# A change to a kernel

A Trainium2 kernel in raw Bass. Each change is traced through the code before it is run; then its result is given, and at the end why.

## The inputs

From the reference program:

~~~python
kernel_name = 'mk_decoder_preln_d2_seqx_r8_5553f2'
~~~

The reference program's inputs, by name, type and shape:

~~~text
x: float32 [16, 128, 128]
ctx_768: float32 [16, 128, 96]
L0_attn_w_qkv: float32 [128, 384]
L0_attn_w_out: float32 [128, 128]
L0_attn_b_out: float32 [128]
L0_xattn_Wq: float32 [128, 128]
L0_xattn_bq: float32 [128]
L0_xattn_Wk: float32 [96, 128]
L0_xattn_bk: float32 [128]
L0_xattn_Wv: float32 [96, 128]
L0_xattn_bv: float32 [128]
L0_xattn_Wo: float32 [128, 128]
L0_xattn_bo: float32 [128]
L0_ffn_Wg: float32 [128, 8]
L0_ffn_bg: float32 [8]
L0_ffn_W1: float32 [8, 128, 512]
L0_ffn_b1: float32 [8, 512]
L0_ffn_W2: float32 [8, 512, 128]
L0_ffn_b2: float32 [8, 128]
L1_attn_Wq: float32 [128, 1024]
L1_attn_Wkv: float32 [128, 2048]
L1_attn_Wo: float32 [1024, 128]
L1_xattn_Wv: float32 [64, 128]
L1_xattn_bv: float32 [64]
L1_xattn_Wt: float32 [64, 96]
L1_xattn_bt: float32 [64]
L1_ffn_w_gate: float32 [352, 128]
L1_ffn_w_up: float32 [352, 128]
L1_ffn_w_down: float32 [128, 352]
~~~

## The kernel

This version passes the check below. Parts that the changes do not touch are left out, as marked.

~~~python
from contextlib import ExitStack
import concourse.bass as bass
from concourse import mybir
F32 = mybir.dt.float32
F32R = mybir.dt.float32r
BF16 = mybir.dt.bfloat16
ALU = mybir.AluOpType
ACT = mybir.ActivationFunctionType
AX = mybir.AxisListType
B = 16
S = 128
D = 128
C = 96
E = 8
H = 16
HD = D // H
NG = 4
SCALE0 = float(HD) ** -0.5
CLAMP = 10000.0
BIG = float(2 ** 100)
EPS_LN = 1e-5
def wait(eng, sem, t, per=1, plus=0):
    value = per * t + plus
    if isinstance(value, int) and value <= 0:
        return
    eng.wait_ge(sem, value)
# ... lines 27 to 35 left out
def valid(t, count):
    return not isinstance(t, int) or 0 <= t < count
# ... lines 38 to 58 left out
def load_block(nc, M, d):
    with ExitStack() as ctx:
        s = semaphores(nc, "load", "x consts cleared stats aggr mv")
        with nc.Block() as block:
# ... lines 63 to 69 left out
            def _(act):
                act.dma_start(M.ident[:, :], d["ident"]).then_inc(s["consts"], 16)
                act.dma_start(M.signs[:, :], d["signs"]).then_inc(s["consts"], 16)
                act.wait_ge(s["consts"], 32)
# ... lines 74 to 87 stand in the diff
                with dve.Fori(0, B) as t:
                    wait(dve, s["aggr"], t)
                    nc.vector.bn_stats(M.stats[:, :], M.x[:, t, :]).then_inc(s["stats"], 1)
                    wait(dve, s["stats"], t, plus=1)
# ... lines 92 to 96 left out
def scales_block(nc, M, tag):
    with ExitStack() as ctx:
        s = semaphores(nc, tag, "var root done")
        with nc.Block() as block:
            @block.vector
            def _(dve):
                nc.vector.tensor_scalar(M.rstd[:, :, 0], M.mv[:, :, 1], EPS_LN, None, ALU.add).then_inc(s["var"], 1)
                dve.wait_ge(s["root"], 1)
                nc.vector.reciprocal(M.rstd[:, :, 0], M.root[:, :]).then_inc(s["done"], 1)
                dve.wait_ge(s["done"], 1)
# ... lines 107 to 109 left out
                nc.scalar.activation(M.root[:, :], M.rstd[:, :, 0], ACT.Sqrt).then_inc(s["root"], 1)
def layer0_attention(nc, M, d, tag, cross):
    with ExitStack() as ctx:
        sb = lambda n, shape, dt=F32: ctx.enter_context(nc.sbuf_tensor(f"{tag}_{n}", shape, dt))
        s = semaphores(nc, tag, """weights masks xn xt_ps xt q_ps q_hi qx qxx k_ps k_hi kx kxx v_ps v_exp
            smax_ps maxed m_clip mt_ps mt mt_hi mt_lo row st_ps probs weighted pv rden o_norm y_ps x_done stats aggr mv
            cload ct_ps ct lt_hi lt_lo lt lrow l_ps clipped""")
        KC = C + 1 if cross else D
        wq = sb("wq", [D, NG, 128])
        wk = sb("wk", [KC, NG, 128])
# ... lines 120 to 126 stand in the diff
        qx = [sb(f"qx{p}", [128, NG, S], F32R) for p in range(2)]
        kx = [sb(f"kx{p}", [128, NG, S], F32R) for p in range(2)]
        row = [sb(f"row{p}", [128, H * S], F32R) for p in range(2)]
        side = sb("side", [128, S], F32R)
        sidef = sb("sidef", [128, S])
        upper = sb("upper", [128, NG * S], BF16)
# ... lines 133 to 146 stand in the diff
        kv = ct if cross else xt
        ROW = 0 if cross else S - 1
        with nc.Block() as block:
            @block.sync
            def _(sp):
                sp.dma_start(wq[:, :, :], d[tag + "_wq"]).then_inc(s["weights"], 16)
                sp.dma_start(wk[:, :, :], d[tag + "_wk"]).then_inc(s["weights"], 16)
                sp.dma_start(wv[:, :], d[tag + "_wv"]).then_inc(s["weights"], 16)
# ... lines 155 to 161 stand in the diff
                    sp.dma_start(upperf[:, :], d["causal_upper"]).then_inc(s["weights"], 16)
                def load_context(t):
                    wait(sp, s["ct_ps"], t)
                    sp.dma_start(cb[:, :], d["ctx"][t, :, :]).then_inc(s["cload"], 16)
                def spread_keys(t, p):
                    wait(sp, s["kx"], t, plus=1)
                    for j in range(4):
# ... lines 169 to 192 stand in the diff
                def spread_queries(t, p):
                    wait(pool, s["qx"], t, plus=1)
                    for j in range(4):
                        r = slice(32 * j, 32 * j + 32)
                        pool.dma_start(qxx[p][r, :, j, :].bitcast(F32), qx[p][r, :, :].bitcast(F32)).then_inc(s["qxx"], 16)
                def step(t, p):
                    if valid(t + 2, B):
# ... lines 200 to 202 left out
            def _(pe):
                def turn_x(t):
                    wait(pe, s["xn"], t, plus=1)
                    wait(pe, s["v_exp"], t)
                    nc.tensor.transpose(xt_bank[:, 0:S], xn[:, :], ident[:, :]).then_inc(s["xt_ps"], 1)
                    if cross:
                        wait(pe, s["cload"], t, per=16, plus=16)
                        wait(pe, s["xt"], t, plus=1)
                        nc.tensor.transpose(misc[0:C, 0:S], cb[:, :], ident[:, :]).then_inc(s["ct_ps"], 1)
                def queries(t):
# ... lines 213 to 222 stand in the diff
                        wait(pe, s["lt_lo" if cross else "mt"], t)
                    nc.tensor.matmul(misc[:, 0:D], kv[:, :], wv[:, :], start=True, stop=True).then_inc(s["v_ps"], 1)
                def keys(t):
                    if cross:
                        wait(pe, s["ct"], t, plus=1)
                    wait(pe, s["qx"], t, plus=1)
                    for g in range(NG):
                        mm = nc.tensor.matmul(qk_bank[:, g * S:(g + 1) * S], wk[:, g, :], kv[:, :], start=True, stop=True)
                    mm.then_inc(s["k_ps"], 1)
                def maxima(t, p, g):
                    if g == 0:
                        wait(pe, s["kxx"], t, per=64, plus=64)
                    wait(pe, s["maxed"], t, per=NG, plus=g - 1)
                    o = smax_bank[g % 2]
                    mm = nc.tensor.matmul(o[:, :], qx[p][:, g, :], kxx[p][:, g, :, :], start=True, stop=cross)
                    if not cross:
                        mm = nc.tensor.matmul(o[:, :], identb[:, :], upper[:, :], start=False, stop=True)
                    mm.then_inc(s["smax_ps"], 1)
                def turn_maxima(t):
                    wait(pe, s["x_done"], t, plus=-1)
                    if cross:
                        wait(pe, s["m_clip"], t, plus=1)
                    else:
                        wait(pe, s["maxed"], t, per=NG, plus=NG)
                    nc.tensor.transpose(misc[0:H, 0:S], m[:, :], ident[:, :]).then_inc(s["mt_ps"], 1)
# ... lines 248 to 256 stand in the diff
                    nc.tensor.matmul(o[:, :], side[:, :], row[p][:, g * 512:(g + 1) * 512],
                                     start=False, stop=True).then_inc(s["st_ps"], 1)
                    if cross:
                        wait(pe, s["clipped"], t, per=NG, plus=g)
                        nc.tensor.matmul(l_bank[:, :], side[:, :], floor[p][:, g * 512:(g + 1) * 512],
                                         start=True, stop=True).then_inc(s["l_ps"], 1)
                def values(t, p, part):
                    if part == 0:
                        wait(pe, s["v_exp"], t, plus=1)
                        wait(pe, s["clipped" if cross else "probs"], t, per=NG, plus=NG)
                        wait(pe, s["o_norm"], t)
                    for j in range(4):
                        for g in range(NG):
                            w = v_exp[p][:, 4 * g + j, :] if part == 0 else M.head_ones[:, 32 * j:32 * j + 32]
                            mm = nc.tensor.matmul(pv_bank[32 * g:32 * g + 32, part * S:(part + 1) * S], w,
                                                  probs[p][:, g, j * S:(j + 1) * S], start=(j == 0), stop=(j == 3))
                    mm.then_inc(s["pv" if part else "weighted"], 1)
                def result(t):
                    wait(pe, s["o_norm"], t, plus=1)
                    if valid(t + 3, B):
                        wait(pe, s["ct" if cross else "xt"], t, plus=4)
                    else:
                        wait(pe, s["v_exp"], B)
# ... lines 280 to 286 stand in the diff
                        turn_x(t + 2)
                        queries(t + 2)
                    if valid(t, B):
                        scores(t, p, 0)
                        scores(t, p, 1)
                    if valid(t - 1, B):
                        result(t - 1)
# ... lines 294 to 304 stand in the diff
                        turn_maxima(t + 1)
                    if valid(t, B):
                        values(t, p, 1)
                    if valid(t + 2, B):
# ... lines 309 to 311 left out
            def _(act):
                def turn_x(t):
                    wait(act, s["xt_ps"], t, plus=1)
                    wait(act, s["q_ps" if cross else "k_ps"], t)
                    nc.scalar.activation(xt[:, :], xt_bank[:, 0:S], ACT.Copy).then_inc(s["xt"], 1)
                    if cross:
                        wait(act, s["ct_ps"], t, plus=1)
                        wait(act, s["k_ps"], t)
                        nc.scalar.activation(ct[0:C, :], misc[0:C, 0:S], ACT.Copy).then_inc(s["ct"], 1)
                def high_queries(t):
                    wait(act, s["q_ps"], t, plus=1)
                    wait(act, s["qx"], t)
                    nc.scalar.activation(q_hi[:, :, :], qk_bank[:, :], ACT.Copy).then_inc(s["q_hi"], 1)
                def high_keys(t):
                    wait(act, s["k_ps"], t, plus=1)
                    wait(act, s["kx"], t)
                    nc.scalar.activation(k_hi[:, :, :], qk_bank[:, :], ACT.Copy).then_inc(s["k_hi"], 1)
                def exps(t, p, g):
                    wait(act, s["pv"], t, plus=-1)
                    wait(act, s["st_ps"], t, per=NG, plus=g + 1)
# ... lines 332 to 346 stand in the diff
                        high_queries(t + 2)
                    if valid(t, B):
                        for g in range(NG):
                            exps(t, p, g)
                    if valid(t + 2, B):
                        high_keys(t + 2)
                    if valid(t + 1, B):
# ... lines 354 to 356 left out
            def _(dve):
                grouped = lambda b: b[:, :].rearrange("p (g s) -> p g s", g=NG)
                def normalise(t):
                    wait(dve, s["xt_ps"], t)
                    nc.vector.tensor_scalar(xn[:, :], x[:, t, :], M.mv[:, t, 0:1], M.rstd[:, t, :],
                                            ALU.subtract, ALU.mult).then_inc(s["xn"], 1)
                def stack_queries(t, p):
                    wait(dve, s["q_hi"], t, plus=1)
                    wait(dve, s["st_ps"], t, per=NG, plus=-NG)
                    wait(dve, s["qxx"], t, per=64)
                    nc.vector.scalar_tensor_tensor(qx[p][:, :, :], q_hi[:, :, :].bitcast(F32), M.signs[:, 0:1], grouped(qk_bank),
                                                   ALU.mult, ALU.add).then_inc(s["qx"], 1)
                def stack_keys(t, p):
                    wait(dve, s["k_hi"], t, plus=1)
                    wait(dve, s["kxx"], t, per=64)
                    nc.vector.scalar_tensor_tensor(kx[p][:, :, :], k_hi[:, :, :].bitcast(F32), M.signs[:, 1:2], grouped(qk_bank),
                                                   ALU.mult, ALU.add).then_inc(s["kx"], 1)
                def expand_values(t, p):
                    wait(dve, s["v_ps"], t, plus=1)
                    wait(dve, s["weighted"], t, plus=-1)
                    o = diagonal(v_exp[p][:, :, :].rearrange("p (g j) c -> p g (j c)", j=4))
                    nc.vector.tensor_copy(o, misc[:, 0:D].rearrange("p (g j c) -> p g j c", g=4, j=4)).then_inc(s["v_exp"], 1)
                def maxima(t, g):
                    mx = m_raw if cross else m
                    if g == 0:
                        wait(dve, s["m_clip" if cross else "mt_ps"], t)
                    wait(dve, s["smax_ps"], t, per=NG, plus=g + 1)
                    nc.vector.tensor_reduce(mx[:, 4 * g:4 * g + 4], smax_bank[g % 2][:, :].rearrange("p (j k) -> p j k", j=4),
                                            AX.X, ALU.max, negate=True).then_inc(s["maxed"], 1)
                    if cross and g == NG - 1:
                        wait(dve, s["maxed"], t, per=NG, plus=NG)
                        wait(dve, s["mt_ps"], t)
                        nc.vector.tensor_scalar(m[:, :], m_raw[:, :], CLAMP / SCALE0, -CLAMP / SCALE0,
# ... lines 390 to 400 stand in the diff
                    nc.vector.scalar_tensor_tensor(probs[p][:, g, :], probs[p][:, g, :], 1.0, l_bank[:, :],
                                                   ALU.min, ALU.max).then_inc(s["clipped"], 1)
                def finish(t):
                    wait(dve, s["pv"], t, plus=1)
# ... lines 405 to 407 left out
                    nc.vector.tensor_tensor(on[:, :], pv_bank[:, 0:S], rden[:, :], ALU.mult).then_inc(s["o_norm"], 1)
                def residual(t):
                    wait(dve, s["y_ps"], t, plus=1)
# ... lines 411 to 418 stand in the diff
                        nc.vector.memset(row[p][:, :].bitcast(F32), 0.0).then_inc(s["masks"], 1)
                        nc.vector.memset(floor[p][:, :].bitcast(F32), 0.0).then_inc(s["masks"], 1)
                    else:
                        nc.vector.tensor_scalar(row[p][:, :].rearrange("p (h q) -> p h q", h=H),
# ... lines 423 to 430 stand in the diff
                                            -BIG, None, ALU.mult).then_inc(s["masks"], 1)
                    nc.vector.tensor_copy(identb[:, :], ident[:, :]).then_inc(s["masks"], 1)
                def step(t, p):
                    if cross and valid(t, B):
                        clip(t, p, 0)
                        clip(t, p, 1)
                    if valid(t - 1, B):
                        residual(t - 1)
                    if cross and valid(t, B):
                        clip(t, p, 2)
                        clip(t, p, 3)
                    if valid(t + 2, B):
                        stack_queries(t + 2, p)
                    if valid(t + 1, B):
                        for g in range(NG):
                            maxima(t + 1, g)
                    if valid(t + 2, B):
                        stack_keys(t + 2, p)
                    if cross and valid(t + 1, B):
                        turn_maxima(t + 1)
                    if valid(t + 2, B):
                        expand_values(t + 2, p)
                    if valid(t, B):
                        finish(t)
                    if valid(t + 3, B):
# ... lines 456 to 458 left out
    M.mv, M.mv_next = M.mv_next, M.mv
    return s
def diagonal(v):
    ap = [list(a) for a in v.ap]
    return bass.AP(v.tensor, v.offset, [ap[0], ap[1], [(32 + HD) * ap[2][0], 4], [ap[2][0], HD]])
def gate_block(nc, M, d):
    with ExitStack() as ctx:
        sb = lambda n, shape, dt=F32: ctx.enter_context(nc.sbuf_tensor(f"gate_{n}", shape, dt))
        s = semaphores(nc, "gate", """load w2 xn xt_ps xt hi lo logit_ps logits step exps sel_ps selt b2_ps x_done
            w_hi w_lo""")
        wg, bg, b2, falling = sb("wg", [D, E]), sb("bg", [1, E]), sb("b2", [E, D]), sb("falling", [S, E])
        xn, xt = [sb(f"xn{j}", [S, D]) for j in range(4)], sb("xt", [D, 4 * S])
# ... lines 471 to 474 left out
        wide = lambda t: t[:, :, :].broadcast_to([S, B, E])
        NB = B // 4
        with nc.Block() as block:
# ... lines 478 to 489 left out
            def _(pe):
                pe.wait_ge(s["load"], 64)
                with pe.Fori(0, NB) as q:
                    wait(pe, s["hi"], q)
                    wait(pe, s["lo"], q)
                    for j in range(4):
                        wait(pe, s["xn"], q, per=4, plus=j + 1)
                        nc.tensor.transpose(turn[:, j * S:(j + 1) * S], xn[j][:, :], M.ident[:, :]).then_inc(s["xt_ps"], 1)
                    wait(pe, s["xt"], q, plus=1)
                    wait(pe, s["logits"], q)
                    for j in range(4):
                        o = logit_bank[:, j * E:(j + 1) * E]
                        nc.tensor.matmul(o, xt[:, j * S:(j + 1) * S], wg[:, :], start=True, stop=False)
                        mm = nc.tensor.matmul(o, M.ones[0:1, 0:S], bg[:, :], start=False, stop=True)
                    mm.then_inc(s["logit_ps"], 1)
                pe.wait_ge(s["step"], 19)
                with pe.Fori(0, NB) as q:
                    wait(pe, s["x_done"], q, per=4)
                    wait(pe, s["selt"], q)
                    for j in range(4):
                        wait(pe, s["xn"], q, per=4, plus=4 * NB + j + 1)
                        nc.tensor.transpose(selt_bank[0:E, j * S:(j + 1) * S], xn[j][:, 0:E], M.ident[:, :]).then_inc(s["sel_ps"], 1)
                    wait(pe, s["selt"], q, plus=1)
                    for j in range(4):
                        mm = nc.tensor.matmul(b2_bank[:, j * S:(j + 1) * S], selt[:, j * S:(j + 1) * S], b2[:, :], start=True, stop=True)
                    mm.then_inc(s["b2_ps"], 1)
            @block.scalar
            def _(act):
                with act.Fori(0, NB) as q:
                    wait(act, s["xt_ps"], q, per=4, plus=4)
                    wait(act, s["logit_ps"], q)
                    nc.scalar.activation(xt[:, :], turn[:, :], ACT.Copy).then_inc(s["xt"], 1)
                    nc.scalar.activation(M.xt_hi[:, q, :], turn[:, :], ACT.Copy).then_inc(s["hi"], 1)
                act.wait_ge(s["step"], 3)
                nc.scalar.activation(p[:, :, :], z[:, :, :], ACT.Exp).then_inc(s["exps"], 1)
                act.wait_ge(s["w2"], 48)
                nc.scalar.activation(M.w1_hi[:, :, :], M.w1[:, :, :], ACT.Copy).then_inc(s["w_hi"], 1)
                with act.Fori(0, NB) as q:
                    wait(act, s["sel_ps"], q, per=4, plus=4)
                    wait(act, s["b2_ps"], q)
                    nc.scalar.activation(selt[:, :], selt_bank[0:E, :], ACT.Copy).then_inc(s["selt"], 1)
            @block.vector
            def _(dve):
                with dve.Fori(0, NB) as q:
                    wait(dve, s["xt_ps"], q, per=4)
                    for j in range(4):
                        nc.vector.tensor_scalar(xn[j][:, :], M.x[:, 4 * q + j, :], M.mv[:, 4 * q + j, 0:1],
                                                M.rstd[:, 4 * q + j, :], ALU.subtract, ALU.mult).then_inc(s["xn"], 1)
                    wait(dve, s["hi"], q, plus=1)
                    nc.vector.tensor_tensor(M.xt_lo[:, q, :], turn[:, :], M.xt_hi[:, q, :].bitcast(F32), ALU.subtract).then_inc(s["lo"], 1)
                    wait(dve, s["logit_ps"], q, plus=1)
                    nc.vector.tensor_copy(z[:, bass.ds(4 * q, 4), :], logit_bank[:, 0:4 * E].rearrange("p (j e) -> p j e", e=E)).then_inc(s["logits"], 1)
                done = [0]
                def then(ins):
                    done[0] += 1
                    ins.then_inc(s["step"], 1)
                    dve.wait_ge(s["step"], done[0])
# ... lines 547 to 569 left out
                V.tensor_tensor(M.w1_lo[:, :, :], M.w1[:, :, :], M.w1_hi[:, :, :].bitcast(F32), ALU.subtract).then_inc(s["w_lo"], 1)
                V.tensor_reduce(r1[:, :, 0], p[:, :, :], AX.X, ALU.add).then_inc(s["exps"], 1)
                dve.wait_ge(s["exps"], 3)
                V.tensor_scalar(r1[:, :, 0], r1[:, :, 0], 1e-8, None, ALU.add).then_inc(s["exps"], 1)
# ... lines 574 to 588 left out
def expert_block(nc, M, d):
    with ExitStack() as ctx:
        sb = lambda n, shape, dt=F32: ctx.enter_context(nc.sbuf_tensor(f"experts_{n}", shape, dt))
# ... lines 592 to 595 left out
        with nc.Block() as block:
            @block.tensor
            def _(pe):
# ... lines 599 to 605 left out
                def down(q, e):
                    wait(pe, s["h"], q, per=4 * E, plus=4 * e + 4)
                    wait(pe, s["x_done"], q, per=4 * E, plus=4 * e - 4)
                    for j in range(4):
                        for c in range(4):
                            mm = nc.tensor.matmul(down_bank[e % 2][:, j * S:(j + 1) * S], h[e % 2][:, c, j * S:(j + 1) * S],
# ... lines 612 to 627 left out
            def _(act):
                def gelu(q, e):
                    wait(act, s["down"], q, per=E, plus=e - 1)
                    for c in range(4):
                        wait(act, s["up"], q, per=4 * E, plus=4 * e + c + 1)
                        nc.scalar.activation(h[e % 2][:, c, :], up_bank[c][:, :], ACT.Gelu_apprx_tanh,
                                             bias=M.b1[:, e, c:c + 1]).then_inc(s["h"], 1)
# ... lines 635 to 656 left out
    M.mv, M.mv_next = M.mv_next, M.mv
def turn_block(nc, M, tag, write):
    with ExitStack() as ctx:
        s = semaphores(nc, tag, "xn xt_ps out")
        xn = [ctx.enter_context(nc.sbuf_tensor(f"{tag}_xn{p}", [S, D], F32)) for p in range(2)]
# ... lines 662 to 686 left out
def batch_attention(nc, M, d):
    with ExitStack() as ctx:
        sb = lambda n, shape, dt=F32: ctx.enter_context(nc.sbuf_tensor(f"over_{n}", shape, dt))
        s = semaphores(nc, "over", """load masks xg proj qe kt vt qb kb smax_ps red raw maxed mt_ps mt row
            st_ps probs pv rden on y_ps y""")
        PAIR, HB = H // 2, 64
        wq, wk = sb("wq", [D, PAIR, 128]), sb("wk", [D, PAIR, 128])
# ... lines 694 to 699 left out
        row = [sb(f"row{p}", [128, H * S], F32R) for p in range(2)]
# ... lines 701 to 703 left out
        m, mt = sb("m", [S, H]), sb("mt", [H, S], F32R)
        probs = sb("probs", [S, H, S])
        rden, on = sb("rden", [128, 4 * S]), sb("on", [128, PAIR, S])
        xt, yt = M.xt_all, M.yt_all
        smax_bank, st_bank, ring, o_bank, den_bank = M.bank[0:2], M.bank[2:4], (M.bank[4], M.bank[7]), M.bank[5], M.bank[6]
        G = 16
        with nc.Block() as block:
# ... lines 711 to 730 left out
            def _(pe):
                def project(t, p):
                    wait(pe, s["xg"], t, plus=1)
                    for half in range(2):
# ... lines 735 to 738 left out
                        for r in range(4):
                            mm = nc.tensor.matmul(ring[half][:, r * S:(r + 1) * S], wq[:, 4 * half + r, :], xg[:, :], start=True, stop=True)
                        mm.then_inc(s["proj"], 1)
                    for half in range(2):
                        wait(pe, s["qe"], t, per=4, plus=2 * half + 2)
                        for r in range(4):
                            mm = nc.tensor.matmul(ring[half][:, r * S:(r + 1) * S], wk[:, 4 * half + r, :], xg[:, :], start=True, stop=True)
# ... lines 746 to 750 left out
                def maxima(t, p):
                    wait(pe, s["qb"], t, plus=1)
                    wait(pe, s["kb"], t, plus=1)
                    for g in range(4):
                        wait(pe, s["red"], t, per=4, plus=g - 1)
                        for j in range(4):
                            h = 4 * g + j
                            mm = nc.tensor.matmul(smax_bank[g % 2][:, j * S:(j + 1) * S], qb[:, h // 2, h % 2, :], kb[:, h // 2, :],
# ... lines 759 to 763 left out
                    nc.tensor.transpose(ring[0][0:H, 0:S], m[:, :], M.ident[:, :]).then_inc(s["mt_ps"], 1)
# ... lines 765 to 776 left out
                def values(t, p, half):
                    wait(pe, s["probs"], t, per=4, plus=2 * half + 2)
                    wait(pe, s["on"], t, per=2, plus=half)
                    for bank, weights in ((o_bank, vt[p]), (den_bank, None)):
                        for r in range(4):
                            for j in range(2):
                                h = 8 * half + 2 * r + j
                                w = M.ones[:, 0:HB] if weights is None else weights[:, h * HB:(h + 1) * HB]
                                mm = nc.tensor.matmul(bank[HB * j:HB * j + HB, r * S:(r + 1) * S], w, probs[:, h, :], start=True, stop=True)
                    mm.then_inc(s["pv"], 1)
                def result(t, p, more):
# ... lines 788 to 790 left out
                    for r in range(PAIR):
                        mm = nc.tensor.matmul(ring[1][:, 0:S], wo[:, r, :], on[:, r, :], start=(r == 0), stop=(r == PAIR - 1))
# ... lines 793 to 889 left out
                    nc.vector.tensor_copy(side[:, :], sidef[:, :]).then_inc(s["masks"], 1)
# ... lines 891 to 905 left out
def back_block(nc, M, tag):
    with ExitStack() as ctx:
        s = semaphores(nc, tag, "y_ps x_done stats aggr mv part")
        part = [ctx.enter_context(nc.sbuf_tensor(f"{tag}_part{p}", [D, S], F32)) for p in range(2)]
# ... lines 910 to 936 left out
    M.mv, M.mv_next = M.mv_next, M.mv
# ... lines 938 to 946 left out
def cosine_block(nc, M, d):
    with ExitStack() as ctx:
        sb = lambda n, shape, dt=F32: [ctx.enter_context(nc.sbuf_tensor(f"cos_{n}{p}", shape, dt)) for p in range(2)]
        s = semaphores(nc, "cos", """load cload0 cload1 xn xt_ps ct_ps xt ct vt_ps vt sq sum_ps norm dot_ps out_ps floor
            inverse cosine x_done stats aggr mv""")
        HC = 64
        wv, wt = ctx.enter_context(nc.sbuf_tensor("cos_wv", [D, HC], F32)), ctx.enter_context(nc.sbuf_tensor("cos_wt", [C, HC], F32))
        bias = ctx.enter_context(nc.sbuf_tensor("cos_bias", [HC, 2], F32))
        xn, xt, cb, ct = sb("xn", [S, D]), sb("xt", [D, S]), sb("cb", [S, C]), sb("ct", [C, S])
# ... lines 956 to 1031 left out
                    nc.vector.tensor_scalar(low[p][:, :], out_bank[:, 0:S], 1e-8, None, ALU.max).then_inc(s["floor"], 1)
# ... lines 1033 to 1048 left out
    M.mv, M.mv_next = M.mv_next, M.mv
# ... lines 1050 to 1064 left out
I = 352
IC = (128, 128, 96)
def fp4_rows_block(nc, M, d):
    with ExitStack() as ctx:
        sb = lambda n, shape, dt=F32: ctx.enter_context(nc.sbuf_tensor(f"q_{n}", shape, dt))
# ... lines 1070 to 1074 left out
        wq, dq = sb("wq", [128, 6 * D]), sb("dq", [D, I])
        scale, inv = sb("scale", [128, B * 8, 1]), sb("inv", [128, B * 8, 1])
        cut = lambda t: t.rearrange("p (n k) -> p n k", k=16)
        with nc.Block() as block:
# ... lines 1079 to 1083 left out
            def _(dve):
                done = [0]
# ... lines 1086 to 1119 left out
            def _(pe):
                pe.wait_ge(s["step"], 20)
                for n in range(2):
                    at = 0
                    for c, rows in enumerate(IC):
                        k = (3 * n + c) * D
                        mm = nc.tensor.transpose(M.bank[n][:, at:at + rows], wq[0:rows, k:k + D], M.ident[0:rows, 0:rows])
# ... lines 1127 to 1129 left out
                for c, rows in enumerate(IC):
                    if rows < 128:
                        nc.tensor.transpose(M.bank[2][:, c * D:(c + 1) * D], dq[:, 0:128], M.ident[:, :])
                    mm = nc.tensor.transpose(M.bank[2][0:rows, c * D:(c + 1) * D], dq[:, at:at + rows], M.ident[:, :])
                    at += rows
                mm.then_inc(s["turned"], 1)
def mlp_block(nc, M, d, out):
    with ExitStack() as ctx:
        sb = lambda n, shape, dt=F32: [ctx.enter_context(nc.sbuf_tensor(f"mlp_{n}{p}", shape, dt)) for p in range(2)]
        s = semaphores(nc, "mlp", """xcopy xt_ps xt gate_ps up_ps silu h parts step ht_ps ht y_ps x_done out""")
        xs, xt, g, h, a, sign = sb("xs", [S, D]), sb("xt", [D, S]), sb("g", [S, I]), sb("h", [S, I]), sb("a", [S, I]), sb("sign", [S, I])
# ... lines 1141 to 1145 left out
        with nc.Block() as block:
# ... lines 1147 to 1153 left out
            def _(pe):
# ... lines 1155 to 1162 left out
                def back(t, p):
# ... lines 1164 to 1166 left out
                    for c, rows in enumerate(IC):
                        mm = nc.tensor.transpose(ht_bank[0:rows, c * S:(c + 1) * S], hq[p][:, at:at + rows], M.ident[:, :])
# ... lines 1169 to 1172 left out
                    for c, rows in enumerate(IC):
                        mm = nc.tensor.matmul(y_bank[:, 0:D], ht[p][0:rows, c, :], M.down_w[0:rows, c, :], start=(c == 0), stop=(c == 2))
# ... lines 1175 to 1180 left out
            def _(act):
# ... lines 1182 to 1193 left out
                def back(t, p):
                    wait(act, s["ht_ps"], t, plus=1)
                    wait(act, s["y_ps"], t, plus=-1)
                    nc.scalar.activation(ht[p][:, 0:2, :], ht_bank[:, 0:2 * S].rearrange("p (c s) -> p c s", c=2), ACT.Copy).then_inc(s["ht"], 1)
                    nc.scalar.activation(ht[p][0:96, 2, :], ht_bank[0:96, 2 * S:3 * S], ACT.Copy).then_inc(s["ht"], 1)
# ... lines 1199 to 1207 left out
            def _(dve):
                def gate(t, p):
# ... lines 1210 to 1212 left out
                    nc.vector.tensor_tensor(h[p][:, :], g[p][:, :], up_bank[p][:, 0:I], ALU.mult).then_inc(s["h"], 1)
# ... lines 1214 to 1222 left out
                def back(t, p):
                    wait(dve, s["y_ps"], t, plus=1)
                    nc.vector.tensor_tensor(M.x[:, t, :], M.x[:, t, :], y_bank[:, 0:D], ALU.add).then_inc(s["x_done"], 1)
# ... lines 1226 to 1252 left out
def build(nc, d, out, stop=99):
    M = Memory()
    with ExitStack() as ctx:
        sb = lambda n, shape, dt=F32: ctx.enter_context(nc.sbuf_tensor(n, shape, dt))
        M.bank = [ctx.enter_context(nc.psum_tensor(f"bank{i}", [128, 512], F32)) for i in range(8)]
        M.x = sb("x", [S, B, D])
        M.scrap = sb("scrap", [1, 1])
        M.stats, M.mv1 = sb("stats", [S, 6]), sb("mv1", [S, 2])
        M.mv, M.mv_next = sb("mv_a", [S, B, 2]), sb("mv_b", [S, B, 2])
        M.root, M.rstd = sb("root", [S, B]), sb("rstd", [S, B, 1])
        M.ident = sb("ident", [128, 128])
        M.signs = sb("signs", [128, 2])
        M.ones = sb("ones", [128, 128])
        M.head_ones = sb("head_ones", [128, 128])
        with ExitStack() as ctx0:
            sb0 = lambda n, shape, dt=F32: ctx0.enter_context(nc.sbuf_tensor(n, shape, dt))
            M.kxx = [sb0(f"kxx{p}", [128, NG, 4, S], F32R) for p in range(2)]
            M.qxx = [sb0(f"qxx{p}", [128, NG, 4, S], F32R) for p in range(2)]
            M.v_exp = [sb0(f"v_exp{p}", [S, H, 32]) for p in range(2)]
            M.floor = [sb0(f"floor{p}", [128, H * S], F32R) for p in range(2)]
            M.minus_clamp = sb0("minus_clamp", [128, 1])
# ... lines 1274 to 1276 left out
            if stop > 1:
                scales_block(nc, M, "scales1")
                second = layer0_attention(nc, M, d, "cross", True)
# ... lines 1280 to 1310 left out
def kernel(**inputs):
    import numpy as np
    import concourse.bacc as bacc
    from concourse.bass_utils import run_bass_kernel_spmd as run
    arrays = layout({k: np.asarray(v) for k, v in inputs.items()})
# ... lines 1316 to 1322 left out
def layout(i):
    import numpy as np
    row = np.arange(128)
    k, q = np.meshgrid(row, row)
    r = {"x": i["x"], "ctx": i["ctx_768"], "ident": np.eye(128, dtype=np.float32)}
    copy = row % 32 // HD
    r["signs"] = np.stack([np.where(copy >= 2, -1, 0), np.where(copy % 2 == 1, -1, 0)], 1).astype(np.float32)
    r["causal_side"] = np.where((k > q) | (q == 127), 1, 0).astype(np.float32)
    r["causal_upper"] = np.where(k > q, 1, 0).astype(np.float32)
    r["two_rows"] = np.where(q < 2, 1, 0).astype(np.float32)
    def four_copies(w):
        n = w.shape[0]
        w = np.broadcast_to(w.reshape(n, NG, 4, 1, HD), (n, NG, 4, 4, HD))
        return np.ascontiguousarray(w.reshape(n, NG, 128))
    w = i["L0_attn_w_qkv"]
# ... lines 1338 to 1344 stand in the diff
    r["gate_wg"], r["gate_bg"], r["gate_b2"] = i["L0_ffn_Wg"], i["L0_ffn_bg"].reshape(1, E), i["L0_ffn_b2"]
    r["falling"] = np.broadcast_to(np.arange(E, 0, -1), (S, E)).astype(np.float32)
    r["w1"] = i["L0_ffn_W1"].transpose(1, 0, 2)
    r["w2"] = i["L0_ffn_W2"].reshape(E, 4, 128, D).transpose(2, 0, 1, 3)
    r["b1"] = i["L0_ffn_b1"].reshape(E, 4, 128).transpose(2, 0, 1)
    HB = 64
    r["over_wq"] = i["L1_attn_Wq"].reshape(D, H // 2, 128)
    r["over_wk"] = i["L1_attn_Wkv"][:, 0:H * HB].reshape(D, H // 2, 128)
    r["over_wv"] = i["L1_attn_Wkv"][:, H * HB:]
    r["over_wo"] = i["L1_attn_Wo"].reshape(H // 2, 128, D).transpose(1, 0, 2)
    blocks = np.arange(8)
    mine = row[:, None] // B == blocks[None, :]
    r["over_own"] = np.where(mine, 0, -BIG).astype(np.float32)
    side, rows = np.zeros((128, 128), np.float32), np.zeros((128, 128), np.float32)
# ... lines 1359 to 1362 left out
    r["cos_bias"] = np.stack([i["L1_xattn_bv"], i["L1_xattn_bt"]], 1)
    chunks = [np.pad(i[f"L1_ffn_w_{n}"], ((0, 3 * 128 - I), (0, 0))).reshape(3, 128, D) for n in ("gate", "up")]
    r["mlp_w"] = np.concatenate(chunks, 0).transpose(1, 0, 2)
    r["mlp_wd"] = i["L1_ffn_w_down"]
    return {k: np.ascontiguousarray(a) for k, a in r.items()}
~~~

## The check

Each version is built for the chip and then run in the instruction-level simulator with its race detector on. The run must end, and the outputs must be finite and agree with the reference within bounds. A version can fail by a data race, a semaphore race, a deadlock, NaN or inf, wrong values, a read of memory that it has not written, or a refusal by the build. The simulator fills memory that was never written with NaN and refuses most reads of bytes that still belong to an earlier tile.

## Change 1, to the kernel above

~~~diff
--- before.py
+++ after.py
@@ -74,14 +74,15 @@
             @block.gpsimd
             def _(pool):
                 nc.gpsimd.memset(M.ones[:, :], 1.0).then_inc(s["cleared"], 1)
+                nc.gpsimd.memset(M.minus_clamp[:, :], -CLAMP).then_inc(s["cleared"], 1)
                 nc.gpsimd.memset(M.head_ones[:, :], 0.0).then_inc(s["cleared"], 1)
                 for p in range(2):
                     nc.gpsimd.memset(M.kxx[p][:, :, :, :].bitcast(F32), 0.0).then_inc(s["cleared"], 1)
                     nc.gpsimd.memset(M.qxx[p][:, :, :, :].bitcast(F32), 0.0).then_inc(s["cleared"], 1)
                     nc.gpsimd.memset(M.v_exp[p][:, :, :], 0.0).then_inc(s["cleared"], 1)
-                pool.wait_ge(s["cleared"], 8)
+                pool.wait_ge(s["cleared"], 9)
                 nc.gpsimd.memset(diagonal(M.head_ones[:, :].rearrange("p (g c) -> p g c", g=1)), 1.0).then_inc(s["cleared"], 1)
-                pool.wait_ge(s["cleared"], 9)
+                pool.wait_ge(s["cleared"], 10)
             @block.vector
             def _(dve):
                 dve.wait_ge(s["x"], 64)
@@ -120,7 +121,9 @@
         wv = sb("wv", [KC, D])
         wo = sb("wo", [D, D])
         bo = sb("bo", [1, D])
-        bq = sb("bq", [1, NG, 128])
+        bqf, bq, bq_lo = sb("bqf", [128, 128]), sb("bq", [128, 128], F32R), sb("bq_lo", [128, 128])
+        select, select4 = sb("select", [128, NG * S], F32R), sb("select4", [128, NG])
+        WEIGHTS = 8 if cross else 7
         xn, xt = sb("xn", [S, D]), sb("xt", [D, S])
         cb, ct = sb("cb", [S, C]), sb("ct", [C + 1, S])
         q_hi, k_hi = sb("q_hi", [128, NG, S], F32R), sb("k_hi", [128, NG, S], F32R)
@@ -133,14 +136,14 @@
         upperf = sb("upperf", [128, S])
         identb = sb("identb", [128, 128], BF16)
         m, m_raw = sb("m", [S, H]), sb("m_raw", [S, H])
-        mt = sb("mt", [H, S], F32R)
-        mt_lo = sb("mt_lo", [H, S], F32R)
-        lt, lt_hi, lt_lo = sb("lt", [H, S]), sb("lt_hi", [H, S], F32R), sb("lt_lo", [H, S], F32R)
+        PARTS = 2 if cross else 1
+        mt = sb("mt", [H, PARTS, S], F32R)
+        lt, lt_parts = sb("lt", [H, S]), sb("lt_parts", [H, 2, S], F32R)
         probs = [sb(f"probs{p}", [S, NG, NG * S]) for p in range(2)]
         rden, on = sb("rden", [128, S]), sb("on", [128, S])
         kxx, qxx, v_exp, ones, x, ident = M.kxx, M.qxx, M.v_exp, M.ones, M.x, M.ident
         floor = M.floor
-        MASKS = 7 if cross else 5
+        MASKS = 12 if cross else 5
         smax_bank, st_bank, qk_bank, pv_bank, l_bank, misc = (
             M.bank[0:2], M.bank[2:4], M.bank[4], M.bank[5], M.bank[6], M.bank[7])
         xt_bank = misc if cross else l_bank
@@ -155,7 +158,9 @@
                 sp.dma_start(wo[:, :], d[tag + "_wo"]).then_inc(s["weights"], 16)
                 sp.dma_start(bo[:, :], d[tag + "_bo"]).then_inc(s["weights"], 16)
                 if cross:
-                    sp.dma_start(bq[:, :, :], d[tag + "_bq"]).then_inc(s["weights"], 16)
+                    sp.wait_ge(s["masks"], 1)
+                    for r in 0, 32:
+                        sp.dma_start(bqf[r:r + NG, :], d[tag + "_bq"]).then_inc(s["weights"], 16)
                     sp.dma_start(sidef[:, :], d["two_rows"]).then_inc(s["weights"], 16)
                 else:
                     sp.dma_start(sidef[:, :], d["causal_side"]).then_inc(s["weights"], 16)
@@ -169,24 +174,21 @@
                         r = slice(32 * j, 32 * j + 32)
                         sp.dma_start(kxx[p][r, :, j, :].bitcast(F32), kx[p][r, :, :].bitcast(F32)).then_inc(s["kxx"], 16)
                 def spread_rows(t, p):
-                    wait(sp, s["mt"], t, plus=1)
-                    sp.dma_start(row[p][ROW:ROW + 1, :].bitcast(F32), mt[:, :].bitcast(F32)).then_inc(s["row"], 16)
-                    if cross:
-                        wait(sp, s["mt_lo"], t, plus=1)
-                        sp.dma_start(row[p][1:2, :].bitcast(F32), mt_lo[:, :].bitcast(F32)).then_inc(s["row"], 16)
-                        wait(sp, s["lt_lo"], t, plus=1)
-                        sp.dma_start(floor[p][0:1, :].bitcast(F32), lt_hi[:, :].bitcast(F32)).then_inc(s["lrow"], 16)
-                        sp.dma_start(floor[p][1:2, :].bitcast(F32), lt_lo[:, :].bitcast(F32)).then_inc(s["lrow"], 16)
+                    for source, ready, target, done in (mt, "mt_lo" if cross else "mt", row, "row"), (lt_parts, "lt_lo", floor, "lrow"):
+                        if source is not lt_parts or cross:
+                            wait(sp, s[ready], t, plus=1)
+                            sp.dma_start(target[p][ROW:ROW + PARTS, :].bitcast(F32).rearrange("r (h s) -> r h s", h=H),
+                                         source[:, :, :].bitcast(F32).rearrange("h r s -> r h s")).then_inc(s[done], 16)
                 sp.wait_ge(s["masks"], MASKS)
                 if cross:
                     load_context(0)
                 def step(t, p):
+                    if cross and valid(t + 3, B):
+                        load_context(t + 3)
                     if valid(t + 1, B):
                         spread_rows(t + 1, 1 - p)
                     if valid(t + 2, B):
                         spread_keys(t + 2, p)
-                    if cross and valid(t + 3, B):
-                        load_context(t + 3)
                 loop_staged(sp, B, step)
             @block.gpsimd
             def _(pool):
@@ -213,10 +215,10 @@
                     wait(pe, s["xt"], t, plus=1)
                     wait(pe, s["kx"], t)
                     for g in range(NG):
-                        o = qk_bank[:, g * S:(g + 1) * S]
-                        mm = nc.tensor.matmul(o, wq[:, g, :], xt[:, :], start=True, stop=not cross)
-                        if cross:
-                            mm = nc.tensor.matmul(o, bq[:, g, :], ones[0:1, 0:S], start=False, stop=True)
+                        mm = nc.tensor.matmul(qk_bank[:, g * S:(g + 1) * S], wq[:, g, :], xt[:, :], start=g == 0 or not cross,
+                                              stop=not cross)
+                    if cross:
+                        mm = nc.tensor.matmul(qk_bank[:, :], bq[:, :], select[:, :], start=False, stop=True)
                     mm.then_inc(s["q_ps"], 1)
                 def project_values(t):
                     if valid(t - 1, B):
@@ -248,9 +250,9 @@
                 def scores(t, p, g):
                     if g == 0:
                         wait(pe, s["qxx"], t, per=64, plus=64)
-                        wait(pe, s["row"], t, per=32 if cross else 16, plus=32 if cross else 16)
+                        wait(pe, s["row"], t, per=16, plus=16)
                         if cross:
-                            wait(pe, s["lrow"], t, per=32, plus=32)
+                            wait(pe, s["lrow"], t, per=16, plus=16)
                     wait(pe, s["probs"], t, per=NG, plus=g - 1)
                     o = st_bank[g % 2]
                     nc.tensor.matmul(o[:, :], kx[p][:, g, :], qxx[p][:, g, :, :], start=True, stop=False)
@@ -280,7 +282,7 @@
                         wait(pe, s["lt_lo" if cross else "mt"], min(t + 2, B))
                     nc.tensor.matmul(misc[:, 0:D], on[:, :], wo[:, :], start=True, stop=False)
                     nc.tensor.matmul(misc[:, 0:D], ones[0:1, 0:S], bo[:, :], start=False, stop=True).then_inc(s["y_ps"], 1)
-                pe.wait_ge(s["weights"], 16 * 7)
+                pe.wait_ge(s["weights"], 16 * WEIGHTS)
                 pe.wait_ge(s["masks"], MASKS)
                 def step(t, p):
                     if valid(t + 2, B):
@@ -294,11 +296,11 @@
                     if valid(t, B):
                         scores(t, p, 2)
                         scores(t, p, 3)
-                    if valid(t + 2, B):
-                        keys(t + 2)
-                    if valid(t + 1, B):
-                        for g in range(NG):
+                    for g in range(NG):
+                        if valid(t + 1, B):
                             maxima(t + 1, 1 - p, g)
+                        if g == 1 and valid(t + 2, B):
+                            keys(t + 2)
                     if valid(t, B):
                         values(t, p, 0)
                     if valid(t + 1, B):
@@ -332,15 +334,15 @@
                     nc.scalar.activation(probs[p][:, g, :], st_bank[g % 2][:, :], ACT.Exp, scale=SCALE0).then_inc(s["probs"], 1)
                 def turn_maxima(t):
                     wait(act, s["mt_ps"], t, plus=1)
-                    wait(act, s["row"], t, per=32 if cross else 16)
-                    nc.scalar.activation(mt[:, :], misc[0:H, 0:S], ACT.Copy).then_inc(s["mt"], 1)
+                    wait(act, s["row"], t, per=16)
+                    nc.scalar.activation(mt[:, 0, :], misc[0:H, 0:S], ACT.Copy).then_inc(s["mt"], 1)
                     if cross:
                         wait(act, s["lt_lo"], t)
                         nc.scalar.activation(lt[:, :], misc[0:H, 0:S], ACT.Exp, bias=M.minus_clamp[0:H, :],
                                              scale=SCALE0).then_inc(s["lt"], 1)
                         wait(act, s["lt"], t, plus=1)
-                        wait(act, s["lrow"], t, per=32)
-                        nc.scalar.activation(lt_hi[:, :], lt[:, :], ACT.Copy).then_inc(s["lt_hi"], 1)
+                        wait(act, s["lrow"], t, per=16)
+                        nc.scalar.activation(lt_parts[:, 0, :], lt[:, :], ACT.Copy).then_inc(s["lt_hi"], 1)
                 def step(t, p):
                     if valid(t + 2, B):
                         turn_x(t + 2)
@@ -390,11 +392,11 @@
                                                 ALU.min, ALU.max).then_inc(s["m_clip"], 1)
                 def turn_maxima(t):
                     wait(dve, s["lt"], t, plus=1)
-                    wait(dve, s["row"], t, per=32)
-                    nc.vector.tensor_tensor(mt_lo[:, :], misc[0:H, 0:S], mt[:, :].bitcast(F32), ALU.subtract).then_inc(s["mt_lo"], 1)
+                    wait(dve, s["row"], t, per=16)
+                    nc.vector.tensor_tensor(mt[:, 1, :], misc[0:H, 0:S], mt[:, 0, :].bitcast(F32), ALU.subtract).then_inc(s["mt_lo"], 1)
                     wait(dve, s["lt_hi"], t, plus=1)
-                    wait(dve, s["lrow"], t, per=32)
-                    nc.vector.tensor_tensor(lt_lo[:, :], lt[:, :], lt_hi[:, :].bitcast(F32), ALU.subtract).then_inc(s["lt_lo"], 1)
+                    wait(dve, s["lrow"], t, per=16)
+                    nc.vector.tensor_tensor(lt_parts[:, 1, :], lt[:, :], lt_parts[:, 0, :].bitcast(F32), ALU.subtract).then_inc(s["lt_lo"], 1)
                 def clip(t, p, g):
                     wait(dve, s["probs"], t, per=NG, plus=g + 1)
                     wait(dve, s["l_ps"], t, per=NG, plus=g + 1)
@@ -411,8 +413,10 @@
                     nc.vector.tensor_tensor(x[:, t, :], x[:, t, :], misc[:, 0:D], ALU.add).then_inc(s["x_done"], 1)
                     wait(dve, s["x_done"], t, plus=1)
                     row_statistics(nc, M, dve, s, t)
+                if cross:
+                    nc.vector.memset(bqf[:, :], 0.0).then_inc(s["masks"], 1)
                 normalise(0)
-                dve.wait_ge(s["weights"], 16 * 7)
+                dve.wait_ge(s["weights"], 16 * WEIGHTS)
                 nc.vector.tensor_copy(side[:, :], sidef[:, :]).then_inc(s["masks"], 1)
                 for p in range(2):
                     if cross:
@@ -423,8 +427,16 @@
                                                 ident[:, :].rearrange("p (a q) -> p a q", a=1).broadcast_to([S, H, S]),
                                                 -BIG, None, ALU.mult).then_inc(s["masks"], 1)
                 if cross:
+                    nc.vector.tensor_copy(bq[:, :], bqf[:, :]).then_inc(s["masks"], 1)
+                    nc.vector.tensor_tensor(select4[:, :], ident[:, 0:NG], ident[:, 32:32 + NG], ALU.add).then_inc(s["masks"], 1)
+                    dve.wait_ge(s["masks"], 8)
+                    nc.vector.tensor_tensor(bq_lo[:, :], bqf[:, :], bq[:, :].bitcast(F32), ALU.subtract).then_inc(s["masks"], 1)
+                    nc.vector.tensor_scalar(select[:, :].rearrange("p (g q) -> p g q", g=NG),
+                                            select4[:, :].rearrange("p (g a) -> p g a", a=1).broadcast_to([S, NG, S]),
+                                            1.0, None, ALU.mult).then_inc(s["masks"], 1)
+                    dve.wait_ge(s["masks"], 10)
+                    nc.vector.tensor_copy(bq[32:64, :], bq_lo[32:64, :]).then_inc(s["masks"], 1)
                     nc.vector.memset(ct[C:C + 1, :], 1.0).then_inc(s["masks"], 1)
-                    nc.vector.memset(M.minus_clamp[:, :], -CLAMP).then_inc(s["masks"], 1)
                 else:
                     nc.vector.tensor_scalar(upper[:, :].rearrange("p (j k) -> p j k", j=4),
                                             upperf[:, :].rearrange("p (a k) -> p a k", a=1).broadcast_to([S, 4, S]),
@@ -1338,7 +1350,7 @@
     r["self_wq"], r["self_wk"] = four_copies(w[:, 0:D]), four_copies(w[:, D:2 * D])
     r["self_wv"], r["self_wo"], r["self_bo"] = np.ascontiguousarray(w[:, 2 * D:]), i["L0_attn_w_out"], i["L0_attn_b_out"].reshape(1, D)
     below = lambda w, b: np.concatenate([w, b.reshape(1, -1)], 0)
-    r["cross_wq"], r["cross_bq"] = four_copies(i["L0_xattn_Wq"]), four_copies(i["L0_xattn_bq"].reshape(1, D))
+    r["cross_wq"], r["cross_bq"] = four_copies(i["L0_xattn_Wq"]), four_copies(i["L0_xattn_bq"].reshape(1, D))[0]
     r["cross_wk"] = four_copies(below(i["L0_xattn_Wk"], i["L0_xattn_bk"]))
     r["cross_wv"] = below(i["L0_xattn_Wv"], i["L0_xattn_bv"])
     r["cross_wo"], r["cross_bo"] = i["L0_xattn_Wo"], i["L0_xattn_bo"].reshape(1, D)
~~~

### Trace

1. The diff, hunk by hunk.
- `load_block`: Pool memset of `M.minus_clamp`; `cleared` waits become 9 and 10.
- Allocations: `bqf`, `bq`, `bq_lo`, `select`, `select4`; `WEIGHTS` is 8 or 7.
- `mt` becomes [H, PARTS, S], `lt_parts` replaces `lt_hi`/`lt_lo`, `mt_lo` goes; `MASKS` is 12 in cross.
- SP: wait on `masks`, then two bias DMAs into `bqf`.
- `spread_rows`: one DMA per target with permuted source; `load_context` moves first.
- `queries`: start only at g 0 in cross, then one bias matmul over `qk_bank`.
- `scores`: `row` and `lrow` counts of 16.
- PE step: `keys` sits between maxima 1 and 2.
- ACT and DVE `turn_maxima`: new slices, counts of 16.
- DVE prologue: builds the bias operands.
- `layout`: `cross_bq` loses its leading dimension.

2. `cleared`: ones 1, minus_clamp 2, head_ones 3, then two rounds of three give 9. `pool.wait_ge(s["cleared"], 9)` is exact, and the diagonal memset makes 10. `M.minus_clamp` lives in `ctx0` beside `kxx`, so it survives until cross reads it as an Exp bias. Block order puts this memset before that read.

3. `weights`: wq, wk, wv, wo, bo are 5; cross adds two `bqf` DMAs and `sidef`, 8 in all. Self adds `sidef` and `upperf`, 7. Both match `WEIGHTS`.

4. Can the new SP wait form a cycle with the DVE's wait on weights? DVE issues `memset(bqf)` first, with masks going to 1, then `normalise(0)`, whose `xt_ps` wait at t=0 is skipped, then waits for 128. SP needs only masks 1 and goes on. The memset is ordered before both DMAs into rows 0:4 and 32:36. No cycle.

5. `masks` in cross: bqf 1; side 2; row and floor for two p, 6; bq 7; select4 8; wait 8; bq_lo 9; select 10; wait 10; bq[32:64] 11; ct 12. The `identb` copy is indented under `else`. In self: side, two rows, upper, identb, 5. All increments come from DVE in order, so neither threshold is ambiguous.

6. Same-engine hazards, since the Trainium skill's VectorE page says DRAIN does not make read-after-write safe. `bq_lo` reads `bq`, written at count 7; wait 8 covers it. `select` reads `select4`, count 8, covered. The copy into `bq[32:64]` reads `bq_lo` (9) and overwrites bytes that `bq_lo` read; wait 10 covers both. Each two-input instruction starts both inputs at partition 0. PE waits for 12 before its first matmul. Closed.

7. Bias value. `four_copies(...)[0]` has shape (4, 128), matching `bqf[r:r+NG, :]`. `select4[r, g]` is 1 for r=g and r=32+g. Output column g*128+q is therefore `bq[g, m] + bq[32+g, m]`, high part plus rounded residual of the same group. Rows elsewhere are zero from the memset; their residuals are also zero. `select` is [128, 512] F32R, one bank of output, K=128. Values agree.

8. Written-bits. In cross g=0 has start=True over 128 output partitions, which clears the bits of the whole bank `M.bank[4]`. g=1, 2, 3 have start=False on clear bits, so they overwrite and set. The bias matmul then finds all 512 columns set and adds. In self every g starts, each on its own columns, with nothing added later. `keys` starts each g likewise, with nothing accumulating. The PSUM rules close this.

9. Query bank reuse: `wait(pe, s["kx"], t)` at t=5 needs five `stack_keys`, so iteration 4's reader is done. For `keys(5)`, `qx >= 6` says `stack_queries(5)` has read the bank.

10. Does moving `keys` deadlock? Step t=3: PE runs scores(3), then maxima(4, 0) with maxed>=15 and maxima(4, 1) with maxed>=16, then keys(5) with qx>=6. DVE runs stack_queries(5) before maxima(4); it needs q_hi from PE's earlier queries(5), st_ps>=16 from scores(3), and earlier qxx DMAs. DVE then does maxima(4, 0), freeing maxima(4, 2). ACT's high_keys(5) follows exps(3), whose scores precede. No cycle. At t=-2 maxima are invalid and keys(0) still runs at g==1; at t=15 maxima(16) and keys(17) are both skipped.

11. `load_context(t + 3)` first: at t=3 it waits for ct_ps>=6, the transpose of context 5, which PE issues at the start of step 3. That needs cload 5, issued in SP step 2, and v_exp>=5 from DVE step 2. DVE's turn_maxima(3) in step 2 waits row>=48, set by spread_rows(2) in SP step 1, whose own context wait is for PE step 1. Every edge points back. At t=-2, load_context(1) waits for ct_ps 1, from turn_x(0), fed by the explicit load_context(0). At t=13 no load is made. `cb` is free at each load because the transpose has finished.

12. `mt` hazards. At t=5 ACT and DVE each wait row>=80, five single DMAs, so spread 4 has read both parts. SP waits `mt_lo >= 6`; DVE wrote that after `lt >= 6`, which ACT raised after its `mt` write. `lt_parts` has the same chain: lrow>=80, `lt_hi`, `lt_lo`. PE wants 16t+16 on each. The target row[p] is last read by scores two iterations earlier, before the PE transpose feeding this `mt`. Each DMA's semaphore has only one transfer in flight. Ordered.

13. Shape of the spread. Cross target: rows 0:2 viewed [2, 16, 128]; source `h r s -> r h s`, also [2, 16, 128]. Part 0 lands in row 0, part 1 in row 1, heads in order, as wanted by `side` with two rows of ones. Self target: row 127, [1, 16, 128].

14. Is that source pattern legal? Its leading dim is r, and h, the partition, comes second. The Trainium skill's DMA page warns that a non-leading dim stepping whole partitions builds and runs, but the chip takes the partition from dim 0 only and mis-addresses. For self r has count 1, so the first dimension that moves is h. For cross r has count 2 and the warning applies squarely: on silicon row 1 and most heads would be suspect. The page also says such a pattern builds, with only the plain transposed form rejected by neuron-cc, and the SBUF page says that flat indexing reads a whole-row step as another partition. In that flat reading, element (r, h, s) is at h*256 + r*128 + s, inside `mt`, exactly the written bytes. The printed lines do not decide which reading the simulator takes; this point remains open.

15. Space: the bias operands add 512 x 3 + 2048 + 16 - 2048 = 1552 bytes per partition; `mt` and `lt_parts` are neutral in cross. Arrays here total about 123 KiB, far below 208 KiB.

16. Weighing: counts, ordering, bits and arithmetic close. The riskiest new access is the permuted `mt` and `lt_parts` DMA source; its flat indexing stays in written, ordered bytes, with `wait(sp, s[ready], t, plus=1)` closing the order, while the chip warning keeps a real chance of refusal or misread. The forecast is a narrow pass in the simulator.

Verdict before the run: it passes the check (chance of passing: 56 in 100).

### Result

The version was refused by the build.

~~~text
AssertionError: Cannot rearrange SBTensorHandle or PSumTensorHandle across different partitions
  line 192, in _: loop_staged(sp, B, step)
  line 43, in loop_staged: step(t, t % 2)
  line 189, in step: spread_rows(t + 1, 1 - p)
  line 181, in spread_rows: source[:, :, :].bitcast(F32).rearrange("h r s -> r h s")).then_inc(s[done], 16)
~~~

## Trying a fix

The message refuses a `rearrange` of an SBUF tensor that moves its partitions; the last frame is the source in `spread_rows`, called for `t + 1`. Change 1 made `mt` [H, PARTS, S] and `lt_parts` [H, 2, S], with h as the partition, and `"h r s -> r h s"` puts r in front of it. Step 14 saw that order but expected it to build. The refusal does not depend on the size of r, so PARTS of 1 does not escape it. Rearranging the target as `h r s` would move its partition r instead. A repair must keep each side's partition first: one DMA for each part, `source[:, r, :]` into one row. Cross then adds 32 to `row` and to `lrow` for each t, self 16 to `row`, so all six waits need `16 * PARTS`. The other printed rearranges of SBUF tensors keep `p` first.

~~~diff
--- before.py
+++ after.py
@@ -178,6 +178,7 @@
                         if source is not lt_parts or cross:
                             wait(sp, s[ready], t, plus=1)
-                            sp.dma_start(target[p][ROW:ROW + PARTS, :].bitcast(F32).rearrange("r (h s) -> r h s", h=H),
-                                         source[:, :, :].bitcast(F32).rearrange("h r s -> r h s")).then_inc(s[done], 16)
+                            for r in range(PARTS):
+                                sp.dma_start(target[p][ROW + r:ROW + r + 1, :].bitcast(F32),
+                                             source[:, r, :].bitcast(F32)).then_inc(s[done], 16)
                 sp.wait_ge(s["masks"], MASKS)
                 if cross:
@@ -251,7 +252,7 @@
                     if g == 0:
                         wait(pe, s["qxx"], t, per=64, plus=64)
-                        wait(pe, s["row"], t, per=16, plus=16)
+                        wait(pe, s["row"], t, per=16 * PARTS, plus=16 * PARTS)
                         if cross:
-                            wait(pe, s["lrow"], t, per=16, plus=16)
+                            wait(pe, s["lrow"], t, per=16 * PARTS, plus=16 * PARTS)
                     wait(pe, s["probs"], t, per=NG, plus=g - 1)
                     o = st_bank[g % 2]
@@ -335,5 +336,5 @@
                 def turn_maxima(t):
                     wait(act, s["mt_ps"], t, plus=1)
-                    wait(act, s["row"], t, per=16)
+                    wait(act, s["row"], t, per=16 * PARTS)
                     nc.scalar.activation(mt[:, 0, :], misc[0:H, 0:S], ACT.Copy).then_inc(s["mt"], 1)
                     if cross:
@@ -342,5 +343,5 @@
                                              scale=SCALE0).then_inc(s["lt"], 1)
                         wait(act, s["lt"], t, plus=1)
-                        wait(act, s["lrow"], t, per=16)
+                        wait(act, s["lrow"], t, per=16 * PARTS)
                         nc.scalar.activation(lt_parts[:, 0, :], lt[:, :], ACT.Copy).then_inc(s["lt_hi"], 1)
                 def step(t, p):
@@ -393,8 +394,8 @@
                 def turn_maxima(t):
                     wait(dve, s["lt"], t, plus=1)
-                    wait(dve, s["row"], t, per=16)
+                    wait(dve, s["row"], t, per=16 * PARTS)
                     nc.vector.tensor_tensor(mt[:, 1, :], misc[0:H, 0:S], mt[:, 0, :].bitcast(F32), ALU.subtract).then_inc(s["mt_lo"], 1)
                     wait(dve, s["lt_hi"], t, plus=1)
-                    wait(dve, s["lrow"], t, per=16)
+                    wait(dve, s["lrow"], t, per=16 * PARTS)
                     nc.vector.tensor_tensor(lt_parts[:, 1, :], lt[:, :], lt_parts[:, 0, :].bitcast(F32), ALU.subtract).then_inc(s["lt_lo"], 1)
                 def clip(t, p, g):
~~~

Each DMA now reads 16 partitions of 128 elements into one row of 2048, the shapes that the passing kernel used, without a rearrange. Two transfers can share `row` or `lrow`, but every wait counts both, and the next pair follows `mt_lo` or `lt_lo`, which follow those waits. No space is added. The cross source now has a row pitch of 256 elements. The bias matmul and moved `keys` have not yet run, so a hidden fault remains possible. Chance of passing: 79 in 100.

The patched version passed the check.

The run confirms that the rearrange was the fault and that the new views build; it was not made on a chip. No hunk was tested alone. The patch cures the fault. It gives up the merged DMAs in cross, two per target again, and the high part of `mt` still waits for `mt_lo`. "keep `p` first" is false of the target view: its partition axis is `r`, kept first. The traceback does not name the layer. If the self layer is built first, as the name `second` for the cross layer suggests, the refusal was met at a count of 1, but the lines that would show it are left out.

## Why change 1 failed

The rule comes from the message: a `rearrange` of an SBTensorHandle or PSumTensorHandle, as the raw Bass tensors here are, may not move the partition axis. On the source side, the arrangement wanted has the part first and the head, which is the partition, second. Before the change `mt` and `mt_lo` were separate two-dimensional tensors, and `lt_hi` and `lt_lo` likewise. Each was sent as `[:, :]` into one row, so no view had to permute anything.

On a chip. The build refuses this version, so no program exists and nothing reaches a chip.

The trace in hindsight. Step 14 reached the right operand and left it open: "The printed lines do not decide which reading the simulator takes". It compared two readings of the address, and took from the DMA page that such a pattern builds. Whether `rearrange` accepts a moved partition axis on an SBUF tensor was assumed. The printed code held a strong hint. The other views of on-chip tensors, such as `"p (g s) -> p g s"` and `"p (h q) -> p h q"`, keep the partition axis first, and only the new source does not.

Step 13 compared element counts and order only, which says nothing about whether the view can be formed. Step 16 still named "a real chance of refusal or misread" but forecast a pass; the semaphore wait it cites orders the transfer and says nothing about its shape. The counts for `masks` and `weights` and the 1552 bytes recount correctly. Step 12's one transfer in flight for each semaphore no longer holds in cross in the patched version: `row` and `lrow` each count two, and each wait takes both.

To carry over. When a change merges DMAs by permuting an SBUF operand with `rearrange`, check that the partition axis stays first in the result before checking counts or order. If the parts must come first, send one DMA for each part and raise every count that waits on them.
